# DLRM embedding gathers, bilinear field-pair interactions and a three-layer top tower

A Trainium2 kernel in raw Bass, and a series of changes to it. Each change is traced through the code, then its result is given.

GpSimd gathers embedding rows into `rows` and `kept_rows`; the tensor engine transposes them into `y_ps` and the vector engine copies them to the ring `xt`. For each duo, quad and batch unit in `ORDER` the tensor engine multiplies `xt` by `kernel_sb` into one of three `y_ps` buffers, and the vector engine multiplies the result by a second field into `products` or `batch_products`. Selector matmuls sum `products` into `sum_ps`, the scalar and vector engines sum `batch_products` into `z_batch`, and three layers turn the pair sums and dense features into outputs. The sync, tensor, scalar and vector engines walk the same `ORDER`; the counters `unit_ready`, `unit_done`, `quad_summed`, `batch_summed`, `bank_kept`, `layer_ready` and `layer_kept` order producers against consumers and guard reuse of each ring.

## The inputs

The reference program's inputs, by name, type and shape:

~~~text
dense_ctx: float32 [2048, 16]
ids: int32 [2048, 32]
tbl_0: float32 [125000, 64]
tbl_1: float32 [12500, 64]
tbl_2: float32 [12500, 64]
tbl_3: float32 [1250, 64]
tbl_4: float32 [1250, 64]
tbl_5: float32 [125000, 64]
tbl_6: float32 [12500, 64]
tbl_7: float32 [12500, 64]
tbl_8: float32 [1000, 64]
tbl_9: float32 [125000, 64]
tbl_10: float32 [12500, 64]
tbl_11: float32 [12500, 64]
tbl_12: float32 [1000, 64]
tbl_13: float32 [1000, 64]
tbl_14: float32 [1250, 64]
tbl_15: float32 [12500, 64]
tbl_16: float32 [1000, 64]
tbl_17: float32 [12500, 64]
tbl_18: float32 [1250, 64]
tbl_19: float32 [1000, 64]
tbl_20: float32 [1000, 64]
tbl_21: float32 [1250, 64]
tbl_22: float32 [1000, 64]
tbl_23: float32 [1250, 64]
tbl_24: float32 [1000, 64]
tbl_25: float32 [1250, 64]
tbl_26: float32 [1000, 64]
tbl_27: float32 [1000, 64]
tbl_28: float32 [1000, 64]
tbl_29: float32 [1250, 64]
tbl_30: float32 [1250, 64]
tbl_31: float32 [1000, 64]
W_top1: float32 [512, 512]
b_top1: float32 [512]
W_top2: float32 [512, 256]
b_top2: float32 [256]
W_top3: float32 [256, 1]
L0_rec_kernel: float32 [64, 496, 64]
~~~

## The kernel

This version passes the check below.

~~~python
import itertools
from contextlib import ExitStack
import concourse.bass as bass
from concourse import mybir
F32 = mybir.dt.float32
I32 = mybir.dt.int32
ALU = mybir.AluOpType
ACT = mybir.ActivationFunctionType
B, F, E = 2048, 32, 64
DENSE, H1, H2 = 16, 512, 256
P = 128
N = 512
TILES = N // P
CHUNKS = B // N
SEGMENTS = ((0, 0, 2), (0, 2, 4), (1, 0, 4), (2, 0, 4), (3, 0, 4))
PAIRS = F // 2
KEPT = 4
ROW_RING = 4
XT_RING = 22
Y_RING = 3
PRODUCT_RING = 4
BATCH_RING = 4
Z_RING = 4
SPECIALS = PAIRS // 4
BATCH_Q = tuple(range(KEPT, PAIRS))
MIXED = 4
SPECIAL_BEHIND = {5: 0, 8: 1, 12: 2}
GRAIN = 4
DVE_SHARE = (8, 6, 6, 6, 6)
BURSTS = (
    "050201 300000 120400 310000 210300 420200 500100 220500 400100 300203 400100 400200 460501 300200",
    "420300 320200 420200 400100 420300 600000 300400 420100 320100 300100 500000 323610T 424300 412300",
    "412200 511000 400100 310010 412300 411300 402400 411100 411400 411300 401401 401200 400200 401300",
    "420100 421300 420100 400200 420100 401500 411301 401301T 411400 412100 412400 402300 411400 400110",
    "411400 410010 411201 401500 402320 410010 423300 402000 411300 411300 401400T 411300 401200 412300",
    "411300 411430 402300 401410 413300 401300 401400 411100 402400 400000 502000 300000T",
)
def chunk(g):
    return SEGMENTS[g][0]
def tiles(g):
    return range(SEGMENTS[g][1], SEGMENTS[g][2])
def half(g):
    return len(tiles(g)) < TILES
def columns(g):
    return slice(SEGMENTS[g][1] * P, SEGMENTS[g][2] * P)
def first_of(c):
    return min(g for g in range(len(SEGMENTS)) if chunk(g) == c)
def last_of(c):
    return max(g for g in range(len(SEGMENTS)) if chunk(g) == c)
def stored_duos():
    duos = []
    for q in range(1, PAIRS):
        duos += [("block", s, q) for s in range(q)]
        if q % 4 == 3:
            duos.append(("special", q // 4, None))
    return duos
def duo_order():
    duos = []
    for q in range(1, PAIRS):
        own = [("block", s, q) for s in range(q) if s >= KEPT or q not in BATCH_Q]
        if 1 < q < KEPT:
            own[0:2] = own[1], own[0]
        if q in SPECIAL_BEHIND:
            own.append(("special", SPECIAL_BEHIND[q], None))
        elif q == PAIRS - 1:
            own.insert(4, ("special", SPECIALS - 1, None))
        duos += own
    return duos
STORED = stored_duos()
PLACE = {duo: d for d, duo in enumerate(STORED)}
DUO = duo_order()
DUOS = len(DUO)
QUADS = DUOS // 2
Z_QUADS = P // 8
Z_BANKS = -(-QUADS // Z_QUADS)
LAST_ROWS = 2 * (QUADS - (Z_BANKS - 1) * Z_QUADS)
PIECES = [(0, 4)] + [(d, d + 8) for d in range(4, len(STORED), 8)]
LAYERS = ([(1, n, kb) for n in range(4) for kb in range(4)] + [(2, n, kb) for n in range(2) for kb in range(4)]
          + [(3, 0, kb) for kb in range(2)])
GROUPS = 7
BANK_ENDS = [min(QUADS, Z_QUADS * (kb + 1)) - 1 for kb in range(Z_BANKS)]
def top_pair(duo):
    return duo[2] if duo[0] == "block" else 4 * duo[1] + 3
def units_of(g, quad):
    pair = (2 * quad, 2 * quad + 1)
    if half(g) and all(DUO[a][0] == "block" for a in pair):
        return [("quad", g, quad)]
    return [("duo", g, a) for a in pair]
def unit_duos(unit):
    return (unit[2],) if unit[0] == "duo" else (2 * unit[2], 2 * unit[2] + 1)
def burst_order(bursts):
    units = [unit for g in range(len(SEGMENTS)) for quad in range(QUADS) for unit in units_of(g, quad)]
    pairs = [(g, q) for g in range(len(SEGMENTS)) for q in range(PAIRS)]
    steps, layers, batches, quads, towers = [], [], [], [], 0
    def take(queue, count):
        assert count <= len(queue)
        taken = queue[:count]
        del queue[:count]
        return taken
    def turn(count):
        turned = take(pairs, count)
        batches.extend([("batch", g, q, t) for g, q in turned if q in BATCH_Q for t in tiles(g)])
        while turned:
            g, q = turned[0]
            together = 2 if turned[1:2] == [(g, q + 1)] and (chunk(g) * PAIRS + q + 1) % XT_RING else 1
            steps.append(("turn", g, tuple(q for _, q in take(turned, together))))
    for burst in bursts:
        duos, turns, before, fill, behind, late = map(int, burst[:6])
        for unit in take(units, duos):
            steps.append(unit)
            if unit[0] == "quad" or unit[2] % 2:
                quads.append((unit[1], unit_duos(unit)[-1] // 2))
        steps += take(layers, before)
        turn(turns)
        if burst[6:]:
            steps.append(("turn_batch", towers))
            towers += 1
        steps += take(batches, fill)
        steps += take(layers, behind)
        turn(late)
        for g, quad in take(quads, len(quads)):
            if quad == (Z_BANKS - 1) * Z_QUADS:
                steps.append(("mix", g))
            steps.append(("sum", g, quad))
            if quad == QUADS - 1 and g == last_of(chunk(g)) and chunk(g) < CHUNKS - 1:
                layers += [("layer", chunk(g)) + piece for piece in LAYERS]
    assert not (units or pairs or batches or layers or quads) and towers == CHUNKS
    return steps
ORDER = burst_order(" ".join(BURSTS).split())
UNIT = [step for step in ORDER if step[0] in ("duo", "quad", "batch", "turn", "turn_batch")]
UNIT_OF = {step: g for g, step in enumerate(UNIT)}
TURN_OF = {(unit[1], q): g for g, unit in enumerate(UNIT) if unit[0] == "turn" for q in unit[2]}
DUO_UNIT = {(unit[1], a): unit for unit in UNIT if unit[0] in ("duo", "quad") for a in unit_duos(unit)}
PRODUCT = [unit for unit in UNIT if unit[0] in ("duo", "quad")]
PRODUCT_OF = {unit: n for n, unit in enumerate(PRODUCT)}
SUM_OF = {step[1:]: n for n, step in enumerate(step for step in ORDER if step[0] == "sum")}
BATCH = [unit for unit in UNIT if unit[0] == "batch"]
BATCH_OF = {unit: n for n, unit in enumerate(BATCH)}
DVE_SUMS = {unit for n, unit in enumerate(BATCH) if n % DVE_SHARE[unit[1]] == 1}
VECTOR_SUMS = list(itertools.accumulate(unit in DVE_SUMS for unit in BATCH))
def field_pair(duo, bank, half):
    kind, s, q = duo
    if kind == "block":
        return 2 * q + bank, 2 * s + half
    a, b, c, d = range(4 * s, 4 * s + 4)
    if bank:
        return (2 * b + 1, 2 * b) if half else (2 * a + 1, 2 * a)
    return (2 * c, 2 * c + 1) if half else (2 * d, 2 * d + 1)
def z_rows():
    def batch_pairs(q):
        return [(i, 2 * q + bank) for bank in range(2) for i in range(2 * KEPT)]
    rows = []
    for kb in range(Z_BANKS):
        for r in range(P):
            column_tile, s, half = r // 32, r % 32 // 2, r % 2
            quad = kb * Z_QUADS + s
            if quad < QUADS:
                duo = DUO[2 * quad + column_tile // 2]
                rows.append(tuple(sorted(field_pair(duo, column_tile % 2, half))))
            else:
                mixed = batch_pairs(BATCH_Q[column_tile]) + [4 * column_tile + i for i in range(4)]
                rows.append(mixed[r % 32 - LAST_ROWS])
    for q in BATCH_Q[MIXED:]:
        rows += batch_pairs(q)
    return rows
def dlrm_tower(nc, ids, tables, pair_kernel, dense, w1, b1, w2, b2, w3, out):
    with ExitStack() as ctx:
        def psum(name, shape):
            return ctx.enter_context(nc.psum_tensor(name, shape, F32))
        def sem(name):
            return ctx.enter_context(nc.semaphore(name))
        def sb(name, shape, dt=F32):
            return ctx.enter_context(nc.sbuf_tensor(name, shape, dt))
        kernel_sb = sb("kernel_sb", [P, len(STORED), 2 * E])
        xt = sb("xt", [P, XT_RING, N])
        special = sb("special", [P, 2, N])
        kept_rows = sb("kept_rows", [P, 2, TILES, 2 * KEPT, E])
        rows = sb("rows", [P, ROW_RING, TILES, 2, E])
        products = sb("products", [P, PRODUCT_RING, 2, N])
        batch_products = sb("batch_products", [P, BATCH_RING, 2, 2 * KEPT, E])
        z_batch = sb("z_batch", [P, TILES, 2, P])
        z_turned = sb("z_turned", [P, N])
        z_sb = sb("z_sb", [P, Z_RING, N])
        w1_sb = sb("w1_sb", [P, 4, H1])
        w2_sb = sb("w2_sb", [P, 4, H2])
        w3_sb = sb("w3_sb", [P, 2, 32])
        b1_sb = sb("b1_sb", [P, 4])
        b2_sb = sb("b2_sb", [P, 2])
        h1_sb = sb("h1_sb", [P, 4, N])
        h2_sb = sb("h2_sb", [P, 2, N])
        idx = sb("idx", [P, B // P, F], I32)
        identity = sb("identity", [P, P])
        selector = sb("selector", [P, 62])
        y_ps = [psum(f"y_ps{i}", [P, 2, N]) for i in range(Y_RING)]
        sum_ps = psum("sum_ps", [P, N])
        layer_ps = psum("layer_ps", [P, N])
        ids_landed = [sem(f"ids_landed{i}") for i in range(2)]
        kept_landed = [[sem(f"kept_landed{lane}_{q}") for q in range(KEPT)] for lane in range(2)]
        rows_landed = [[sem(f"rows_landed{lane}_{i}") for i in range(ROW_RING)] for lane in range(2)]
        identity_cleared = sem("identity_cleared")
        identity_made = sem("identity_made")
        selector_cleared = sem("selector_cleared")
        selector_made = sem("selector_made")
        z_cleared = sem("z_cleared")
        kernel_landed = [sem(f"kernel_landed{i}") for i in range(len(PIECES))]
        weights_landed = sem("weights_landed")
        dense_landed = sem("dense_landed")
        special_landed = sem("special_landed")
        unit_ready = sem("unit_ready")
        unit_done = sem("unit_done")
        quad_summed = sem("quad_summed")
        batch_summed = {"vector": sem("batch_summed_dve"), "scalar": sem("batch_summed_act")}
        mixed = sem("mixed")
        bank_kept = sem("bank_kept")
        layer_ready = sem("layer_ready")
        layer_kept = sem("layer_kept")
        out_written = sem("out_written")
        def slot_of(g, q):
            return (chunk(g) * PAIRS + q) % XT_RING
        def x_of(g, q):
            return xt[:, slot_of(g, q), columns(g)]
        def rows_of(g, q, t):
            if q < KEPT:
                return kept_rows[:, chunk(g) % 2, t, 2 * q:2 * q + 2]
            return rows[:, (q - KEPT) % ROW_RING, t]
        def lane(g):
            return int(SEGMENTS[g][1] > 0)
        def landed(g, q):
            return kept_landed[lane(g)][q] if q < KEPT else rows_landed[lane(g)][(q - KEPT) % ROW_RING]
        def landings(g, q):
            uses, own = (1, 1) if q < KEPT else ((PAIRS - KEPT) // ROW_RING, (q - KEPT) // ROW_RING + 1)
            before = sum(len(tiles(i)) for i in range(g) if lane(i) == lane(g))
            return 2 * 16 * (uses * before + own * len(tiles(g)))
        def z_of(c, kb):
            return z_sb[:, (c * Z_BANKS + kb) % Z_RING] if kb < Z_BANKS else z_turned[:]
        def batch_sums(unit):
            n = BATCH_Q.index(unit[2])
            if n < MIXED:
                return z_batch[:, unit[3], 0, 32 * n + LAST_ROWS:32 * n + LAST_ROWS + 16]
            return z_batch[:, unit[3], 1, 16 * (n - MIXED):16 * (n - MIXED) + 16]
        def half_place(a):
            return int(DUO[a][1] > DUO[a ^ 1][1])
        def product_of(g, a):
            unit = DUO_UNIT[g, a]
            first = half_place(a) * (N // 2) if unit[0] == "quad" else 0
            return PRODUCT_OF[unit] % PRODUCT_RING, slice(first, first + len(tiles(g)) * P)
        def batch_owner(unit):
            return "vector" if unit in DVE_SUMS else "scalar"
        def batches_summed(owner, upto):
            by_vector = VECTOR_SUMS[upto]
            return by_vector if owner == "vector" else upto + 1 - by_vector
        def last_batch(g, blocks):
            return max(n for n, unit in enumerate(BATCH) if unit[1] == g and unit[2] in blocks)
        def tower_bank(c, layer, n):
            if c < CHUNKS - 1 or layer == 3:
                return layer_ps[:]
            return y_ps[n // 2][:, n % 2] if layer == 1 else y_ps[2][:, n]
        def out_row(c):
            return 32 * (c % 4)
        def group(c, layer, n):
            return c * GROUPS + {1: n, 2: 4 + n, 3: 6}[layer]
        block = ctx.enter_context(nc.Block())
        @block.gpsimd
        def _(pool):
            nc.gpsimd.memset(identity[:], 0.0).then_inc(identity_cleared, 1)
            pool.wait_ge(identity_cleared, 1)
            nc.gpsimd.affine_select(out=identity[:], in_=identity[:], compare_op=ALU.not_equal, fill=1.0, base=0,
                                    pattern=[[-1, P]], channel_multiplier=1).then_inc(identity_made, 1)
            for g in range(len(SEGMENTS)):
                c, before = chunk(g), first_of(chunk(g)) - 1
                if g == 0:
                    pool.wait_ge(ids_landed[0], 16)
                elif g == first_of(1):
                    pool.wait_ge(ids_landed[1], 16)
                for q in range(PAIRS):
                    if q < KEPT and c >= 2:
                        pool.wait_ge(unit_done, max(UNIT_OF[unit] for unit in BATCH if chunk(unit[1]) == c - 2) + 1)
                    elif q >= KEPT + ROW_RING:
                        pool.wait_ge(unit_ready, TURN_OF[g, q - ROW_RING] + 1)
                    elif q >= KEPT and c:
                        pool.wait_ge(unit_ready, TURN_OF[before, q - ROW_RING + PAIRS - KEPT] + 1)
                    for h in range(2):
                        j = 2 * q + h
                        for t in tiles(g):
                            n = c * TILES + t
                            pool.indirect_dma_start(rows_of(g, q, t)[:, h, :], None, tables[j],
                                                    bass.IndirectOffsetOnAxis(ap=idx[:, n, j:j + 1], axis=0)
                                                    ).then_inc(landed(g, q), 16)
        @block.sync
        def _(sp):
            sp.dma_start(idx[:, 0:TILES], ids[:, 0:TILES]).then_inc(ids_landed[0], 16)
            for p, (lo, hi) in enumerate(PIECES):
                sp.dma_start(kernel_sb[:, lo:hi, :], pair_kernel[:, lo:hi, :]).then_inc(kernel_landed[p], 16)
                if p == 3:
                    sp.dma_start(idx[:, TILES:], ids[:, TILES:]).then_inc(ids_landed[1], 16)
            for dst, src in ((w1_sb, w1), (w2_sb, w2), (w3_sb, w3), (b1_sb, b1), (b2_sb, b2)):
                sp.dma_start(dst[:], src).then_inc(weights_landed, 16)
            def place_dense(c):
                first = c * TILES
                for m in range(4):
                    sp.dma_start(z_batch[:, :, 0, 32 * m + 32 - 4:32 * m + 32],
                                 dense[:, first:first + TILES, 4 * m:4 * m + 4]).then_inc(dense_landed, 16)
            def place_special(g, u):
                n = g * SPECIALS + u
                if n:
                    before = DUO_UNIT[(n - 1) // SPECIALS, DUO.index(("special", (n - 1) % SPECIALS, None))]
                    sp.wait_ge(unit_done, UNIT_OF[before] + 1)
                sp.wait_ge(unit_done, TURN_OF[g, 4 * u + 3] + 1)
                low, high, cols = slice(0, E), slice(E, P), columns(g)
                sp.dma_start(special[low, 1, cols], x_of(g, 4 * u)[low, :]).then_inc(special_landed, 16)
                sp.dma_start(special[high, 1, cols], x_of(g, 4 * u + 1)[low, :]).then_inc(special_landed, 16)
                sp.dma_start(special[high, 0, cols], x_of(g, 4 * u + 2)[high, :]).then_inc(special_landed, 16)
                sp.dma_start(special[low, 0, cols], x_of(g, 4 * u + 3)[high, :]).then_inc(special_landed, 16)
            def write_out(c):
                sp.wait_ge(layer_kept, group(c, 3, 0) + 1)
                row = out_row(c)
                sp.dma_start(out[:, c * N:c * N + N], z_turned[row:row + 1, :]).then_inc(out_written, 16)
            sp.wait_ge(z_cleared, 1)
            place_dense(0)
            for step in ORDER:
                if step[0] == "turn":
                    for q in step[2]:
                        if q % 4 == 3:
                            place_special(step[1], q // 4)
                elif step[0] == "mix" and step[1] == last_of(chunk(step[1])) and chunk(step[1]) < CHUNKS - 1:
                    sp.wait_ge(mixed, step[1] + 1)
                    place_dense(chunk(step[1]) + 1)
                elif step == ("layer", step[1]) + LAYERS[-1]:
                    write_out(step[1])
            write_out(CHUNKS - 1)
            sp.wait_ge(out_written, CHUNKS * 16)
        @block.tensor
        def _(pe):
            low, high = slice(0, E), slice(E, P)
            def turn_half(into, rows_of_tile, part):
                return nc.tensor.transpose(into, rows_of_tile[part, :], identity[part, part])
            def turn(y, g, pairs):
                for n, q in enumerate(pairs):
                    pe.wait_ge(landed(g, q), landings(g, q))
                    for m, t in enumerate(tiles(g)):
                        x, place = rows_of(g, q, t).rearrange("p h e -> p (h e)"), (n * len(tiles(g)) + m) * E
                        turn_half(y[:, 0, place:place + E], x, low)
                        last = turn_half(y[:, 1, place:place + E], x, high)
                last.then_inc(unit_ready, 1)
            def wait_for_batches(g, blocks):
                upto = last_batch(g, blocks)
                pe.wait_ge(batch_summed["scalar"], batches_summed("scalar", upto))
                if batches_summed("vector", upto):
                    pe.wait_ge(batch_summed["vector"], batches_summed("vector", upto))
            def turn_batch(y, c):
                for g in range(first_of(c), last_of(c) + 1):
                    wait_for_batches(g, BATCH_Q)
                for t in range(TILES):
                    turn_half(y[:, 0, t * E:t * E + E], z_batch[:, t, 1, :], low)
                    last = turn_half(y[:, 1, t * E:t * E + E], z_batch[:, t, 1, :], high)
                last.then_inc(unit_ready, 1)
            def mix(g):
                pe.wait_ge(bank_kept, (g + 1) * Z_BANKS - 1)
                wait_for_batches(g, BATCH_Q[:MIXED])
                pe.wait_ge(dense_landed, (chunk(g) + 1) * 4 * 16)
                pe.wait_ge(z_cleared, 1)
                for t in tiles(g):
                    last = nc.tensor.matmul(sum_ps[:, t * P:(t + 1) * P], z_batch[:, t, 0, :], identity[:],
                                            start=(t == tiles(g)[0]), stop=False)
                last.then_inc(mixed, 1)
            def duo(y, g, a):
                kind, s, q = DUO[a]
                d, y = PLACE[DUO[a]], y[:, :, 0:len(tiles(g)) * P]
                if kind == "block":
                    nc.tensor.matmul(y[:, 0, :], kernel_sb[low, d, :], x_of(g, q)[low, :], start=True, stop=True)
                    last = nc.tensor.matmul(y[:, 1, :], kernel_sb[high, d, :], x_of(g, q)[high, :], start=True, stop=True)
                else:
                    nc.tensor.matmul(y[low, 0, :], kernel_sb[low, d, low], x_of(g, 4 * s + 3)[low, :], start=True, stop=True)
                    nc.tensor.matmul(y[low, 1, :], kernel_sb[high, d, low], x_of(g, 4 * s)[high, :], start=True, stop=True)
                    nc.tensor.matmul(y[high, 0, :], kernel_sb[low, d, high], x_of(g, 4 * s + 2)[low, :],
                                     start=True, stop=True)
                    last = nc.tensor.matmul(y[high, 1, :], kernel_sb[high, d, high], x_of(g, 4 * s + 1)[high, :],
                                            start=True, stop=True)
                last.then_inc(unit_ready, 1)
            def quad(y, g, number):
                for a in (2 * number, 2 * number + 1):
                    d, q, place = PLACE[DUO[a]], DUO[a][2], slice(half_place(a) * (N // 2), half_place(a) * (N // 2) + N // 2)
                    nc.tensor.matmul(y[:, 0, place], kernel_sb[low, d, :], x_of(g, q)[low, :], start=True, stop=True)
                    last = nc.tensor.matmul(y[:, 1, place], kernel_sb[high, d, :], x_of(g, q)[high, :], start=True, stop=True)
                last.then_inc(unit_ready, 1)
            def batch(y, g, q, t):
                d, samples = PLACE["block", 0, q], slice(t * P, t * P + P)
                x = xt[:, slot_of(g, q), samples]
                nc.tensor.matmul(y[:, 0, :], x[low, :],
                                 kernel_sb[low, d:d + KEPT, :].rearrange("p d f -> p (d f)"), start=True, stop=True)
                nc.tensor.matmul(y[:, 1, :], x[high, :],
                                 kernel_sb[high, d:d + KEPT, :].rearrange("p d f -> p (d f)"),
                                 start=True, stop=True).then_inc(unit_ready, 1)
            def add_up(g, quad):
                pe.wait_ge(unit_done, UNIT_OF[DUO_UNIT[g, 2 * quad + 1]] + 1)
                kb, s = quad // Z_QUADS, quad % Z_QUADS
                if s == 0 and g * Z_BANKS + kb >= 1:
                    pe.wait_ge(bank_kept, g * Z_BANKS + kb)
                last_bank = kb == Z_BANKS - 1
                for m in range(4):
                    slot, place = product_of(g, 2 * quad + m // 2)
                    last = nc.tensor.matmul(sum_ps[32 * m:32 * m + 32, columns(g)], selector[:, 30 - 2 * s:62 - 2 * s],
                                            products[:, slot, m % 2, place],
                                            start=(s == 0 and not last_bank), stop=(quad in BANK_ENDS))
                last.then_inc(quad_summed, 1)
            def layer(c, l, n, kb):
                if kb == 0 and group(c, l, n):
                    pe.wait_ge(layer_kept, group(c, l, n))
                if l == 1:
                    if n == 0 and kb == 0 and c == 0:
                        pe.wait_ge(weights_landed, 5 * 16)
                    if n == 0 and kb < Z_BANKS:
                        pe.wait_ge(bank_kept, last_of(c) * Z_BANKS + kb + 1)
                    elif n == 0:
                        pe.wait_ge(unit_done, UNIT_OF["turn_batch", c] + 1)
                    last = nc.tensor.matmul(layer_ps[:], w1_sb[:, kb, n * P:n * P + P], z_of(c, kb),
                                            start=(kb == 0), stop=(kb == 3))
                elif l == 2:
                    last = nc.tensor.matmul(layer_ps[:], w2_sb[:, kb, n * P:n * P + P], h1_sb[:, kb],
                                            start=(kb == 0), stop=(kb == 3))
                else:
                    last = nc.tensor.matmul(layer_ps[out_row(c):out_row(c) + 32], w3_sb[:, kb, :], h2_sb[:, kb],
                                            start=(kb == 0), stop=(kb == 1))
                if kb == 3 or l == 3 and kb == 1:
                    last.then_inc(layer_ready, 1)
            def last_tower(c):
                pe.wait_ge(unit_done, len(UNIT))
                pe.wait_ge(bank_kept, (last_of(c) + 1) * Z_BANKS - 1)
                early = [kb for kb in range(4) if kb != Z_BANKS - 1]
                for n in range(4):
                    for kb in early:
                        nc.tensor.matmul(tower_bank(c, 1, n), w1_sb[:, kb, n * P:n * P + P], z_of(c, kb),
                                         start=(kb == 0), stop=False)
                pe.wait_ge(bank_kept, (last_of(c) + 1) * Z_BANKS)
                for n in range(4):
                    nc.tensor.matmul(tower_bank(c, 1, n), w1_sb[:, Z_BANKS - 1, n * P:n * P + P], z_of(c, Z_BANKS - 1),
                                     start=False, stop=True).then_inc(layer_ready, 1)
                for kb in range(4):
                    pe.wait_ge(layer_kept, group(c, 1, kb) + 1)
                    for n in range(2):
                        last = nc.tensor.matmul(tower_bank(c, 2, n), w2_sb[:, kb, n * P:n * P + P], h1_sb[:, kb],
                                                start=(kb == 0), stop=(kb == 3))
                        if kb == 3:
                            last.then_inc(layer_ready, 1)
                for kb in range(2):
                    pe.wait_ge(layer_kept, group(c, 2, kb) + 1)
                    last = nc.tensor.matmul(layer_ps[out_row(c):out_row(c) + 32], w3_sb[:, kb, :], h2_sb[:, kb],
                                            start=(kb == 0), stop=(kb == 1))
                last.then_inc(layer_ready, 1)
            pe.wait_ge(identity_made, 1)
            pe.wait_ge(selector_made, 2)
            turned, pieces, g = 0, 0, 0
            for step in ORDER:
                kind = step[0]
                if kind == "sum":
                    add_up(step[1], step[2])
                    continue
                if kind == "mix":
                    mix(step[1])
                    continue
                if kind == "layer":
                    layer(*step[1:])
                    continue
                y = y_ps[g % Y_RING]
                if g >= Y_RING:
                    pe.wait_ge(unit_done, g - Y_RING + 1)
                if kind in ("duo", "quad", "batch"):
                    duos = [] if kind == "batch" else [DUO[a] for a in unit_duos(step)]
                    pairs = [step[2]] if kind == "batch" else [top_pair(of) for of in duos]
                    needed = max(TURN_OF[step[1], q] for q in pairs) + 1
                    if needed > turned:
                        turned = needed
                        pe.wait_ge(unit_done, turned)
                    place = max([PLACE[of] for of in duos] or [PLACE["block", KEPT - 1, step[2]]])
                    while pieces < len(PIECES) and PIECES[pieces][0] <= place:
                        pe.wait_ge(kernel_landed[pieces], 16)
                        pieces += 1
                if kind == "duo":
                    duo(y, *step[1:])
                elif kind == "quad":
                    quad(y, *step[1:])
                elif kind == "batch":
                    batch(y, *step[1:])
                elif kind == "turn":
                    turn(y, *step[1:])
                else:
                    turn_batch(y, step[1])
                g += 1
            last_tower(CHUNKS - 1)
        @block.scalar
        def _(act):
            def copy(dst, src):
                return nc.scalar.activation(dst, src, ACT.Copy)
            def copy_bank(g, kb):
                act.wait_ge(quad_summed, SUM_OF[g, BANK_ENDS[kb]] + 1)
                c = chunk(g)
                if c and kb == 1:
                    act.wait_ge(layer_ready, group(c - 1, 1, 3) + 1)
                copy(z_of(c, kb)[:, columns(g)], sum_ps[:, columns(g)]).then_inc(bank_kept, 1)
            def keep_layer(c, l, n):
                act.wait_ge(layer_ready, group(c, l, n) + 1)
                bank = tower_bank(c, l, n)
                if l == 1:
                    nc.scalar.activation(h1_sb[:, n], bank, ACT.Relu, bias=b1_sb[:, n:n + 1]).then_inc(layer_kept, 1)
                elif l == 2:
                    nc.scalar.activation(h2_sb[:, n], bank, ACT.Relu, bias=b2_sb[:, n:n + 1]).then_inc(layer_kept, 1)
                else:
                    row = out_row(c)
                    copy(z_turned[row:row + 32], bank[row:row + 32, :]).then_inc(layer_kept, 1)
            def sum_pair(unit, column):
                n = BATCH_OF[unit]
                if column == 0:
                    act.wait_ge(unit_done, UNIT_OF[unit] + 1)
                    if chunk(unit[1]) and unit[2:] == (BATCH_Q[0], 0):
                        act.wait_ge(mixed, unit[1])
                    if chunk(unit[1]) and unit[2:] == (BATCH_Q[MIXED], 0):
                        act.wait_ge(unit_ready, UNIT_OF["turn_batch", chunk(unit[1]) - 1] + 1)
                product = batch_products[:, n % BATCH_RING, column // 8, column % 8, :]
                last = nc.scalar.activation(product, product, ACT.Copy, accum_out=batch_sums(unit)[:, column:column + 1])
                if column == 15:
                    last.then_inc(batch_summed["scalar"], 1)
            act.wait_ge(weights_landed, 5 * 16)
            open_sums, g = [], 0
            for step in ORDER:
                kind = step[0]
                if kind == "sum" and step[2] in BANK_ENDS:
                    copy_bank(step[1], step[2] // Z_QUADS)
                elif kind == "layer" and (step[4] == 3 or step[2:] == LAYERS[-1]):
                    keep_layer(*step[1:4])
                if kind == "batch" and BATCH_OF[step] >= BATCH_RING:
                    due = [pair for pair in open_sums if BATCH_OF[pair[0]] <= BATCH_OF[step] - BATCH_RING]
                    for unit, column in due:
                        sum_pair(unit, column)
                    del open_sums[:len(due)]
                if kind == "batch" and step not in DVE_SUMS:
                    open_sums += [(step, column) for column in range(16)]
                ready = [pair for pair in open_sums if UNIT_OF[pair[0]] + 2 <= g][:GRAIN]
                for unit, column in ready:
                    sum_pair(unit, column)
                del open_sums[:len(ready)]
                if kind in ("duo", "quad", "batch", "turn", "turn_batch"):
                    g += 1
            for n in range(4):
                keep_layer(CHUNKS - 1, 1, n)
            for n in range(2):
                keep_layer(CHUNKS - 1, 2, n)
            keep_layer(CHUNKS - 1, 3, 0)
        @block.vector
        def _(dve):
            nc.vector.memset(selector[:], 0.0).then_inc(selector_cleared, 1)
            dve.wait_ge(selector_cleared, 1)
            nc.vector.memset(selector[0:E, 30:31], 1.0).then_inc(selector_made, 1)
            nc.vector.memset(selector[E:P, 31:32], 1.0).then_inc(selector_made, 1)
            nc.vector.memset(z_batch[:, :, 0, :], 0.0).then_inc(z_cleared, 1)
            def by_halves(columns_of_tiles):
                return columns_of_tiles.rearrange("p (t b n) -> p b t n", b=2, n=E)
            def sum_batch(unit):
                dve.wait_ge(unit_done, UNIT_OF[unit] + 1)
                if chunk(unit[1]) and unit[2] < BATCH_Q[MIXED]:
                    dve.wait_ge(mixed, unit[1])
                nc.vector.tensor_reduce(batch_sums(unit),
                                        batch_products[:, BATCH_OF[unit] % BATCH_RING].rearrange("p b i e -> p (b i) e"),
                                        mybir.AxisListType.X, ALU.add).then_inc(batch_summed["vector"], 1)
            open_sums = []
            for step in ORDER:
                kind = step[0]
                if kind == "sum":
                    for unit in open_sums:
                        sum_batch(unit)
                    open_sums = []
                if kind in ("sum", "mix", "layer"):
                    continue
                g = UNIT_OF[step]
                y = y_ps[g % Y_RING]
                dve.wait_ge(unit_ready, g + 1)
                if kind in ("duo", "quad"):
                    n, duos = PRODUCT_OF[step], unit_duos(step)
                    if n >= PRODUCT_RING:
                        old = PRODUCT[n - PRODUCT_RING]
                        dve.wait_ge(quad_summed, SUM_OF[old[1], unit_duos(old)[0] // 2] + 1)
                    of, s, _ = DUO[duos[0]]
                    into, cols = products[:, n % PRODUCT_RING], columns(step[1])
                    size = len(tiles(step[1])) * P
                    if kind == "quad":
                        lower, upper = sorted(slot_of(step[1], DUO[a][1]) for a in duos)
                        by = xt[:, lower:upper + 1:upper - lower, cols].unsqueeze(1).to_broadcast([P, 2, 2, size])
                        nc.vector.tensor_tensor(into.rearrange("p b (d n) -> p b d n", d=2),
                                                y[:].rearrange("p b (d n) -> p b d n", d=2), by, ALU.mult).then_inc(unit_done, 1)
                    else:
                        if of == "block":
                            by = x_of(step[1], s).unsqueeze(1).to_broadcast([P, 2, size])
                        else:
                            dve.wait_ge(special_landed, 4 * 16 * (step[1] * SPECIALS + s + 1))
                            by = special[:, :, cols]
                        nc.vector.tensor_tensor(into[:, :, 0:size], y[:, :, 0:size], by, ALU.mult).then_inc(unit_done, 1)
                elif kind == "batch":
                    c, t = chunk(step[1]), step[3]
                    n = BATCH_OF[step]
                    if n >= BATCH_RING:
                        if BATCH[n - BATCH_RING] in open_sums:
                            sum_batch(open_sums.pop(0))
                        owner = batch_owner(BATCH[n - BATCH_RING])
                        dve.wait_ge(batch_summed[owner], batches_summed(owner, n - BATCH_RING))
                    by = kept_rows[:, c % 2, t].rearrange("p i e -> p (i e)").unsqueeze(1).to_broadcast([P, 2, N])
                    into = batch_products[:, n % BATCH_RING].rearrange("p b i e -> p b (i e)")
                    nc.vector.tensor_tensor(into, y[:], by, ALU.mult).then_inc(unit_done, 1)
                    if step in DVE_SUMS:
                        open_sums.append(step)
                elif kind == "turn":
                    pairs, size = step[2], len(tiles(step[1])) * P
                    slot = slot_of(step[1], pairs[0])
                    into = xt[:, slot:slot + len(pairs), columns(step[1])]
                    if len(pairs) == 1:
                        into, turned = by_halves(into[:, 0]), y[:, :, 0:size // 2].rearrange("p b (t n) -> p b t n", n=E)
                    else:
                        into = into.rearrange("p s (t b n) -> p b s t n", b=2, n=E)
                        turned = y[:, :, 0:size].rearrange("p b (s t n) -> p b s t n", s=2, n=E)
                    nc.vector.tensor_copy(into, turned).then_inc(unit_done, 1)
                else:
                    if step[1]:
                        dve.wait_ge(out_written, step[1] * 16)
                    nc.vector.tensor_copy(by_halves(z_turned[:]), y[:, :, 0:N // 2].rearrange("p b (t n) -> p b t n", n=E)
                                          ).then_inc(unit_done, 1)
def kernel(**inputs):
    import numpy as np
    import concourse.bacc as bacc
    from concourse.bass_utils import run_bass_kernel_spmd
    pair_number = {}
    for i in range(F):
        for j in range(i + 1, F):
            pair_number[i, j] = len(pair_number)
    ids = np.ascontiguousarray(np.asarray(inputs["ids"]).reshape(B // P, P, F).transpose(1, 0, 2))
    by_pair = np.asarray(inputs["L0_rec_kernel"]).transpose(1, 0, 2)
    pair_kernel = np.empty((2, E, len(STORED), 2, E), np.float32)
    for d, duo in enumerate(STORED):
        for bank in range(2):
            for half in range(2):
                moving, by = field_pair(duo, bank, half)
                own = by_pair[pair_number[by, moving]] if by < moving else by_pair[pair_number[moving, by]].T
                pair_kernel[bank, :, d, half, :] = own
    pair_kernel = pair_kernel.reshape(P, len(STORED), 2 * E)
    pairs = len(pair_number)
    w1_rows = [pair_number[r] if isinstance(r, tuple) else pairs + r for r in z_rows()]
    w1 = np.ascontiguousarray(np.asarray(inputs["W_top1"])[w1_rows].reshape(4, P, H1).transpose(1, 0, 2))
    w2 = np.ascontiguousarray(np.asarray(inputs["W_top2"]).reshape(4, P, H2).transpose(1, 0, 2))
    w3 = np.ascontiguousarray(np.broadcast_to(np.asarray(inputs["W_top3"]).reshape(2, P).T[:, :, None], (P, 2, 32)))
    b1 = np.ascontiguousarray(np.asarray(inputs["b_top1"]).reshape(4, P).T)
    b2 = np.ascontiguousarray(np.asarray(inputs["b_top2"]).reshape(2, P).T)
    dense = np.ascontiguousarray(np.asarray(inputs["dense_ctx"]).reshape(B // P, P, DENSE).transpose(1, 0, 2))
    arrays = {"ids": ids, "pair_kernel": pair_kernel, "dense": dense, "w1": w1, "b1": b1, "w2": w2, "b2": b2, "w3": w3}
    for f in range(F):
        arrays[f"tbl_{f}"] = np.ascontiguousarray(inputs[f"tbl_{f}"])
    nc = bacc.Bacc("TRN2", target_bir_lowering=False, num_devices=1)
    ap = {n: nc.dram_tensor(n + "_dram", a.shape, mybir.dt.from_np(a.dtype), kind="ExternalInput").ap()
          for n, a in arrays.items()}
    out = nc.dram_tensor("out_dram", (1, B), F32, kind="ExternalOutput").ap()
    dlrm_tower(nc, ap["ids"], [ap[f"tbl_{f}"] for f in range(F)], ap["pair_kernel"], ap["dense"], ap["w1"], ap["b1"],
               ap["w2"], ap["b2"], ap["w3"], out)
    r = run_bass_kernel_spmd(nc, [{n + "_dram": a for n, a in arrays.items()}], core_ids=[0])
    return r.results[0]["out_dram"].reshape(B, 1)
~~~

## The check

Each version is built for the chip and then run in the instruction-level simulator with its race detector on. The run must end, and the outputs must be finite and agree with the reference within bounds. A version can fail by a data race (a PSUM bank conflict among them), a semaphore race, a deadlock, NaN or inf, wrong values, a read of memory that it has not written, or a refusal by the build. The simulator fills memory that was never written with NaN and refuses most reads of bytes that still belong to an earlier tile.

## Change 1, to the kernel above

This one passes the check and is taken as given; some later changes start from it.

~~~diff
--- before.py
+++ after.py
@@ -18,7 +18,7 @@
 ROW_RING = 4
 XT_RING = 22
 Y_RING = 3
-PRODUCT_RING = 4
+PRODUCT_RING = 7
 BATCH_RING = 4
 Z_RING = 4
 SPECIALS = PAIRS // 4
@@ -78,6 +78,12 @@
 LAYERS = ([(1, n, kb) for n in range(4) for kb in range(4)] + [(2, n, kb) for n in range(2) for kb in range(4)]
           + [(3, 0, kb) for kb in range(2)])
 GROUPS = 7
+FIELDS = [(g, q, h) for g in range(len(SEGMENTS)) for q in range(PAIRS) for h in range(2)]
+def opens_flight(field):
+    g, q, h = field
+    return h == 0 and q % (4 if half(g) else 2) == 0
+FLIGHT = [n for n, field in enumerate(FIELDS) if opens_flight(field)]
+LANDED_FIRST = {FIELDS[n]: FIELDS[n - 1] for n in FLIGHT if FIELDS[n] > (0, KEPT + 1, 1)}
 BANK_ENDS = [min(QUADS, Z_QUADS * (kb + 1)) - 1 for kb in range(Z_BANKS)]
 def top_pair(duo):
     return duo[2] if duo[0] == "block" else 4 * duo[1] + 3
@@ -231,6 +237,8 @@
             uses, own = (1, 1) if q < KEPT else ((PAIRS - KEPT) // ROW_RING, (q - KEPT) // ROW_RING + 1)
             before = sum(len(tiles(i)) for i in range(g) if lane(i) == lane(g))
             return 2 * 16 * (uses * before + own * len(tiles(g)))
+        def landed_by(g, q, h):
+            return landings(g, q) - (1 - h) * 16 * len(tiles(g))
         def z_of(c, kb):
             return z_sb[:, (c * Z_BANKS + kb) % Z_RING] if kb < Z_BANKS else z_turned[:]
         def batch_sums(unit):
@@ -266,23 +274,34 @@
             pool.wait_ge(identity_cleared, 1)
             nc.gpsimd.affine_select(out=identity[:], in_=identity[:], compare_op=ALU.not_equal, fill=1.0, base=0,
                                     pattern=[[-1, P]], channel_multiplier=1).then_inc(identity_made, 1)
+            def pair_behind(g, q):
+                return (g, q + 1) if q + 1 < PAIRS else (g + 1, 0)
+            def wait_for_slot(g, q):
+                if g == len(SEGMENTS):
+                    return
+                c, ahead = chunk(g), first_of(chunk(g)) - 1
+                if q == 0 and c >= 2:
+                    pool.wait_ge(unit_done, max(UNIT_OF[unit] for unit in BATCH if chunk(unit[1]) == c - 2) + 1)
+                elif q >= KEPT + ROW_RING:
+                    pool.wait_ge(unit_ready, TURN_OF[g, q - ROW_RING] + 1)
+                elif q >= KEPT and c:
+                    pool.wait_ge(unit_ready, TURN_OF[ahead, q - ROW_RING + PAIRS - KEPT] + 1)
             for g in range(len(SEGMENTS)):
-                c, before = chunk(g), first_of(chunk(g)) - 1
+                c = chunk(g)
                 if g == 0:
                     pool.wait_ge(ids_landed[0], 16)
                 elif g == first_of(1):
                     pool.wait_ge(ids_landed[1], 16)
                 for q in range(PAIRS):
-                    if q < KEPT and c >= 2:
-                        pool.wait_ge(unit_done, max(UNIT_OF[unit] for unit in BATCH if chunk(unit[1]) == c - 2) + 1)
-                    elif q >= KEPT + ROW_RING:
-                        pool.wait_ge(unit_ready, TURN_OF[g, q - ROW_RING] + 1)
-                    elif q >= KEPT and c:
-                        pool.wait_ge(unit_ready, TURN_OF[before, q - ROW_RING + PAIRS - KEPT] + 1)
                     for h in range(2):
                         j = 2 * q + h
+                        if (g, q, h) in LANDED_FIRST:
+                            of = LANDED_FIRST[g, q, h]
+                            pool.wait_ge(landed(*of[:2]), landed_by(*of))
                         for t in tiles(g):
                             n = c * TILES + t
+                            if h == 1 and t == tiles(g)[-1]:
+                                wait_for_slot(*pair_behind(g, q))
                             pool.indirect_dma_start(rows_of(g, q, t)[:, h, :], None, tables[j],
                                                     bass.IndirectOffsetOnAxis(ap=idx[:, n, j:j + 1], axis=0)
                                                     ).then_inc(landed(g, q), 16)
@@ -650,7 +669,7 @@
     arrays = {"ids": ids, "pair_kernel": pair_kernel, "dense": dense, "w1": w1, "b1": b1, "w2": w2, "b2": b2, "w3": w3}
     for f in range(F):
         arrays[f"tbl_{f}"] = np.ascontiguousarray(inputs[f"tbl_{f}"])
-    nc = bacc.Bacc("TRN2", target_bir_lowering=False, num_devices=1)
+    nc = bacc.Bacc("TRN2", target_bir_lowering=False, num_devices=1, dynamic_dma_scratch_size=2048)
     ap = {n: nc.dram_tensor(n + "_dram", a.shape, mybir.dt.from_np(a.dtype), kind="ExternalInput").ap()
           for n, a in arrays.items()}
     out = nc.dram_tensor("out_dram", (1, B), F32, kind="ExternalOutput").ap()
~~~

## Change 2, to the kernel above

~~~diff
--- before.py
+++ after.py
@@ -18,7 +18,7 @@
 ROW_RING = 4
 XT_RING = 22
 Y_RING = 3
-PRODUCT_RING = 4
+PRODUCT_RING = 7
 BATCH_RING = 4
 Z_RING = 4
 SPECIALS = PAIRS // 4
~~~

The change raises `PRODUCT_RING` from four to seven, so `products` holds seven slots and each slot is reused later. Two things are to be checked: whether the vector engine's `quad_summed` wait covers the last read of a `products` slot before it is overwritten, and whether the larger `products` fits in SBUF beside the other buffers and the DMA scratch.

Product n goes to slot `PRODUCT_OF[unit] % PRODUCT_RING`, and before writing it the vector engine takes `old = PRODUCT[n - PRODUCT_RING]` and waits for `SUM_OF[old[1], unit_duos(old)[0] // 2] + 1`. With seven slots both expressions use seven, so `old` is the previous owner of the slot. Its only readers are among the four matmuls of `add_up`, and `last.then_inc(quad_summed, 1)` sits on the fourth; matmuls complete in program order, so the count covers all four reads. This place holds.

`products` is [P, 7, 2, 512] in fp32: 7 × 4096 = 28672 bytes per partition where four slots took 16384. The buffers allocated up to `b2_sb` then sum to 209176 bytes: `kernel_sb` 63488, `xt` 45056, `products` 28672, `kept_rows` and `batch_products` 16384 each, and 39192 for the other ten.

Of 229376 bytes the default DMA scratch takes 16384, which leaves 212992. After `b2_sb` at most 3816 remain, and the next call, `h1_sb = sb("h1_sb", [P, 4, N])`, needs 4 × 512 × 4 = 8192. The build stops there.

Verdict: the build refuses it.

Result: the version was refused by the build.

~~~text
AssertionError: ran out of SBUF while allocating tensor h1_sb (dt.float32[128, 4, 512]); need 8192B, have 3640B (base=225704, top=229344)
  line 657, in kernel: dlrm_tower(nc, ap["ids"], [ap[f"tbl_{f}"] for f in range(F)], ap["pair_kernel"], ap["dense"], ap["w1"], ap["b1"],
  line 189, in dlrm_tower: h1_sb = sb("h1_sb", [P, 4, N])
  line 173, in sb: return ctx.enter_context(nc.sbuf_tensor(name, shape, dt))
~~~

## Change 3, on top of change 1

~~~diff
--- before.py
+++ after.py
@@ -18,7 +18,7 @@
 ROW_RING = 4
 XT_RING = 22
 Y_RING = 3
-PRODUCT_RING = 7
+PRODUCT_RING = 4
 BATCH_RING = 4
 Z_RING = 4
 SPECIALS = PAIRS // 4
@@ -28,12 +28,13 @@
 GRAIN = 4
 DVE_SHARE = (8, 6, 6, 6, 6)
 BURSTS = (
-    "050201 300000 120400 310000 210300 420200 500100 220500 400100 300203 400100 400200 460501 300200",
-    "420300 320200 420200 400100 420300 600000 300400 420100 320100 300100 500000 323610T 424300 412300",
-    "412200 511000 400100 310010 412300 411300 402400 411100 411400 411300 401401 401200 400200 401300",
-    "420100 421300 420100 400200 420100 401500 411301 401301T 411400 412100 412400 402300 411400 400110",
-    "411400 410010 411201 401500 402320 410010 423300 402000 411300 411300 401400T 411300 401200 412300",
-    "411300 411430 402300 401410 413300 401300 401400 411100 402400 400000 502000 300000T",
+    "000006 000402 400301 200000 000101 400301 200001 000200 000001 700100 000001 600301 900000 100002 210601",
+    "400000 000003 400403 700502 100101 700200 200102 000202 400500 500200 600302 800001 101000T 002000 003001",
+    "001001 000300 400121 003351 400521 200200 001101 504301 600401 300301 600201 400400 400101 300400 500200",
+    "600101 000001 400302 700000 000100 100200 600202 402001 000300 100100 002101T 400120 300001 100100 000221",
+    "402511 003000 500301 401000 000001 713400 300100 200201 400200 200301 002021 400300 701200 503501 512201",
+    "400200 000001 200201 400400 000001 500301 703502T 501401 100100 500001 100500 104101 714500 614301 700000",
+    "010200 404500 101010 500300 000001 602600 600100 000100 200200 600120 600000T",
 )
 def chunk(g):
     return SEGMENTS[g][0]
~~~

The change returns `PRODUCT_RING` to four and replaces `BURSTS`, which reorders duos, turns, batches and layers, while keeping the paced gathers and the 2048 scratch. Two things are to be checked: whether every turn into an `xt` slot follows that slot's last reader in `ORDER`, and whether the tensor engine can reach each sum awaited through `quad_summed` while its `y_ps` waits depend on `unit_done`.

Units 0 to 41 of the new `ORDER` turn pairs 0 to 12 of segment 0, into slots 0 to 12 of the 22 in `xt`, each once. No slot is reused in that stretch, so no reader loses its data there.

The first nine bursts give units 0 to 33, holding products 0 to 11 and the sums of quads 0 to 9. Burst `700100` then takes quads 10 to 16 as units 34 to 40, products 12 to 18, and one batch as unit 41. Its seven sums stand behind unit 41.

Product 16 is unit 38. With `PRODUCT_RING` at 4 its `old` is product 12, quad 10, so the vector engine waits for `quad_summed` to reach 11, and ten sums stand ahead of this burst. The eleventh lies behind unit 41 on the tensor engine. There `pe.wait_ge(unit_done, g - Y_RING + 1)` asks for 41 − 3 + 1 = 39, which is units 0 to 38 finished. The vector engine holds unit 38, so `unit_done` stays at 38: the product waits for the sum and the sum for the product.

Verdict: it deadlocks.

Result: the version deadlocked.

~~~text
DeadlockException: Deadlock detected!
simulate(): machine quiescent with 53 timeline(s) still parked — deadlock:
  core 0 I-1727: parked on SemWait { wait: SyncWait { sync_type: semaphore, id: 143, ant_name: Some("unit_done"), wait_mode: sem_ge_imm, wait_value: Some(49), wait_reg: None }, receive_overhead_ns: 0 }
  core 0 I-2123: parked on DeviceAcquire { device: Engine { engine: PE, component: WAIT_STAGE }, role: OTHER, parts: DeviceParts { mask: 65535, mode: 0 } }
  core 0 I-2123: parked on SemWait { wait: SyncWait { sync_type: semaphore, id: 143, ant_name: Some("unit_done"), wait_mode: sem_ge_imm, wait_value: Some(39), wait_reg: None }, receive_overhead_ns: 29 }
  core 0 I-2124: parked on DeviceAcquire { device: Engine { engine: PE, component: WAIT_STAGE }, role: OTHER, parts: DeviceParts { mask: 65535, mode: 0 } }
[cut]
~~~

## Change 4, on top of change 1

~~~diff
--- before.py
+++ after.py
@@ -18,7 +18,7 @@
 ROW_RING = 4
 XT_RING = 22
 Y_RING = 3
-PRODUCT_RING = 7
+PRODUCT_RING = 4
 BATCH_RING = 4
 Z_RING = 4
 SPECIALS = PAIRS // 4
@@ -669,7 +669,7 @@
     arrays = {"ids": ids, "pair_kernel": pair_kernel, "dense": dense, "w1": w1, "b1": b1, "w2": w2, "b2": b2, "w3": w3}
     for f in range(F):
         arrays[f"tbl_{f}"] = np.ascontiguousarray(inputs[f"tbl_{f}"])
-    nc = bacc.Bacc("TRN2", target_bir_lowering=False, num_devices=1, dynamic_dma_scratch_size=2048)
+    nc = bacc.Bacc("TRN2", target_bir_lowering=False, num_devices=1)
     ap = {n: nc.dram_tensor(n + "_dram", a.shape, mybir.dt.from_np(a.dtype), kind="ExternalInput").ap()
           for n, a in arrays.items()}
     out = nc.dram_tensor("out_dram", (1, B), F32, kind="ExternalOutput").ap()
~~~

The change returns `PRODUCT_RING` to four and restores the default DMA scratch size, keeping the paced gathers and the moved slot waits. Two things are to be checked: whether all SBUF buffers fit beside the default scratch, and whether each `quad_summed` wait for a `products` slot names a sum that the tensor engine reaches without needing the blocked product.

Four slots make `products` 4 × 4096 = 16384 bytes per partition, and all buffers together 211984. With no scratch size passed, the DMA descriptors take the default 16384. The total is 228368 of 229376 bytes, so the buffers fit.

Sums stand at the end of their burst. Product n waits for the quad of product n − 4, so a wait names a sum of its own burst only in `500100`, `600000`, `500000`, `511000`, the `400100` after it, and `502000`. In `500100` product 17 waits for quad 11, and one batch stands between. In none of the six do more than one unit stand between. The tensor engine's `y_ps` wait, `g - Y_RING + 1`, lets it issue two units past an unfinished one. The layers between, one in `511000` and two in `502000`, wait at most for layers kept in an earlier burst, so it reaches each sum.

`wait_for_slot` holds pair q's last gather for the turn of pair q − 3 or of the preceding segment. For chunks 2 and 3 it awaits batches that end after turns (2, 3) and (3, 5), while the held gather feeds pair 15. No count needs it.

Verdict: it passes the check.

Result: the version passed the check.
